# Prologue rework: third split parts of q and k on GpSimd, splat amplitude folded into the split, normalisation ahead of parameter preparation

A Trainium2 kernel in raw Bass, reviewed for correctness before it was run.

## The reference

~~~python
import numpy as np
import jax
import jax.numpy as jnp
def _softmax(x, axis=-1):
    return jax.nn.softmax(x, axis=axis)
def _gelu(x):
    return jax.nn.gelu(x, approximate=True)
def _silu(x):
    return jax.nn.silu(x)
def _sigmoid(x):
    return jax.nn.sigmoid(x)
def _layernorm(x, axis=-1, eps=1e-05):
    m = jnp.mean(x, axis=axis, keepdims=True)
    v = jnp.var(x, axis=axis, keepdims=True)
    return (x - m) / jnp.sqrt(v + eps)
def _scatter_add(tgt, idx, src, axis=0):
    return tgt.at[idx].add(src)
def _segment_sum(src, seg, n):
    return jax.ops.segment_sum(src, seg, n)
kernel_name = 'mk_prb_d1_jaxref_r8_17d34e'
def setup_inputs(seed: int=0):
    np.random.seed(seed)
    _w = jnp.asarray
    def _L0_attn_setup():
        import jax, jax.numpy as jnp
        import numpy as np
        H, NS = (16, 8)
        key = jax.random.key(seed)
        ks = jax.random.split(key, 8)
        B, S, Dm = (1, 256, 256)
        hd = Dm // H
        return {'hidden_states': jax.random.normal(ks[0], (B, S, Dm), jnp.float32), 'Wq': jax.random.normal(ks[1], (Dm, Dm), jnp.float32) * 0.02, 'Wk': jax.random.normal(ks[2], (Dm, Dm), jnp.float32) * 0.02, 'Wv': jax.random.normal(ks[3], (Dm, Dm), jnp.float32) * 0.02, 'Wo': jax.random.normal(ks[4], (Dm, Dm), jnp.float32) * 0.02, 'splat_positions': jax.random.normal(ks[5], (H, NS, hd), jnp.float32) * 0.02, 'splat_directions': jax.random.normal(ks[6], (H, NS, hd), jnp.float32) * 0.02, 'splat_log_scales': jnp.full((H, NS), np.float32(np.log(0.8)), jnp.float32), 'splat_log_amplitudes': jnp.full((H, NS), np.float32(-np.log(NS)), jnp.float32), 'directional_strength': jnp.float32(0.4), 'position_sensitivity': jnp.float32(0.3), 'gsa_strength': jnp.float32(-4.0)}
    _L0_attn_in = _L0_attn_setup()
    def _L0_ffn_setup():
        import jax, jax.numpy as jnp
        import numpy as np
        E = 16
        K = 2
        D = 256
        I = 176
        CAP = 128
        VOCAB = 16160
        key = jax.random.key(seed)
        ks = jax.random.split(key, 11)
        B, S = (4, 128)
        sd = 1.0 / np.sqrt(D)
        si = 1.0 / np.sqrt(I)
        return {'x': jax.random.normal(ks[0], (B, S, D), jnp.float32), 'input_ids': jax.random.randint(ks[1], (B, S), 0, VOCAB, dtype=jnp.int64), 'gate_w': jax.random.normal(ks[2], (E, D), jnp.float32) * sd, 'gate_b': jax.random.normal(ks[3], (E,), jnp.float32) * 0.01, 'W1': jax.random.normal(ks[4], (E, I, D), jnp.float32) * sd, 'W3': jax.random.normal(ks[5], (E, I, D), jnp.float32) * sd, 'W2': jax.random.normal(ks[6], (E, D, I), jnp.float32) * si, 'Ws1': jax.random.normal(ks[7], (I, D), jnp.float32) * sd, 'Ws3': jax.random.normal(ks[8], (I, D), jnp.float32) * sd, 'Ws2': jax.random.normal(ks[9], (D, I), jnp.float32) * si}
    _L0_ffn_in = _L0_ffn_setup()
    _d = {'L0_attn_hidden_states': _L0_attn_in['hidden_states'], 'L0_attn_Wq': _L0_attn_in['Wq'], 'L0_attn_Wk': _L0_attn_in['Wk'], 'L0_attn_Wv': _L0_attn_in['Wv'], 'L0_attn_Wo': _L0_attn_in['Wo'], 'L0_attn_splat_positions': _L0_attn_in['splat_positions'], 'L0_attn_splat_directions': _L0_attn_in['splat_directions'], 'L0_attn_splat_log_scales': _L0_attn_in['splat_log_scales'], 'L0_attn_splat_log_amplitudes': _L0_attn_in['splat_log_amplitudes'], 'L0_attn_directional_strength': _L0_attn_in['directional_strength'], 'L0_attn_position_sensitivity': _L0_attn_in['position_sensitivity'], 'L0_attn_gsa_strength': _L0_attn_in['gsa_strength'], 'L0_ffn_input_ids': _L0_ffn_in['input_ids'], 'L0_ffn_gate_w': _L0_ffn_in['gate_w'], 'L0_ffn_gate_b': _L0_ffn_in['gate_b'], 'L0_ffn_W1': _L0_ffn_in['W1'], 'L0_ffn_W3': _L0_ffn_in['W3'], 'L0_ffn_W2': _L0_ffn_in['W2'], 'L0_ffn_Ws1': _L0_ffn_in['Ws1'], 'L0_ffn_Ws3': _L0_ffn_in['Ws3'], 'L0_ffn_Ws2': _L0_ffn_in['Ws2']}
    _x0 = _d['L0_attn_hidden_states']
    _d['L0_attn_hidden_states'] = jax.random.normal(jax.random.fold_in(jax.random.key(seed), 1), (1, 1024, 256), dtype=_x0.dtype)
    del _x0
    return _d
def reference(L0_attn_hidden_states, L0_attn_Wq, L0_attn_Wk, L0_attn_Wv, L0_attn_Wo, L0_attn_splat_positions, L0_attn_splat_directions, L0_attn_splat_log_scales, L0_attn_splat_log_amplitudes, L0_attn_directional_strength, L0_attn_position_sensitivity, L0_attn_gsa_strength, L0_ffn_input_ids, L0_ffn_gate_w, L0_ffn_gate_b, L0_ffn_W1, L0_ffn_W3, L0_ffn_W2, L0_ffn_Ws1, L0_ffn_Ws3, L0_ffn_Ws2):
    def _L0_attn_ref(hidden_states, Wq, Wk, Wv, Wo, splat_positions, splat_directions, splat_log_scales, splat_log_amplitudes, directional_strength, position_sensitivity, gsa_strength):
        import jax, jax.numpy as jnp
        import numpy as np
        H, NS = (16, 8)
        B, S, Dm = hidden_states.shape
        Hn, Ns, hd = splat_positions.shape
        def heads(x):
            return x.reshape(B, S, Hn, hd).transpose(0, 2, 1, 3)
        q = heads(hidden_states @ Wq.T)
        k = heads(hidden_states @ Wk.T)
        v = heads(hidden_states @ Wv.T)
        scores = jnp.einsum('bhid,bhjd->bhij', q, k) / jnp.sqrt(jnp.float32(hd))
        mask = jnp.tril(jnp.ones((S, S), bool))
        neg = jnp.finfo(scores.dtype).min
        def out_proj(attn):
            o = jnp.einsum('bhij,bhjd->bhid', attn, v)
            return o.transpose(0, 2, 1, 3).reshape(B, S, Dm) @ Wo.T
        std_out = out_proj(jax.nn.softmax(jnp.where(mask, scores, neg), axis=-1))
        scales = jnp.exp(splat_log_scales)
        amps = jnp.exp(splat_log_amplitudes)
        dirn = splat_directions / (jnp.linalg.norm(splat_directions, axis=-1, keepdims=True) + 1e-08)
        def splat_feats(x):
            diff = x[:, :, :, None, :] - splat_positions[None, :, None, :, :]
            gauss = jnp.exp(-0.5 * jnp.sum(diff * diff, -1) / (scales ** 2)[None, :, None, :])
            dirp = jnp.tanh(jnp.einsum('bhsnd,hnd->bhsn', diff, dirn))
            return (gauss, dirp)
        qg, qd = splat_feats(q)
        kg, kd = splat_feats(k)
        amp_b = amps[None, :, None, :]
        splat_attn = jnp.einsum('bhin,bhjn->bhij', amp_b * qg, kg) + directional_strength * jnp.einsum('bhin,bhjn->bhij', amp_b * qg * qd, kg * kd)
        gsa_scores = scores + position_sensitivity * splat_attn
        gsa_out = out_proj(jax.nn.softmax(jnp.where(mask, gsa_scores, neg), axis=-1))
        blend = jnp.minimum(jnp.float32(0.03), jax.nn.sigmoid(gsa_strength) * 0.15)
        return (1.0 - blend) * std_out + blend * gsa_out
    def _L0_ffn_ref(x, input_ids, gate_w, gate_b, W1, W3, W2, Ws1, Ws3, Ws2):
        import jax, jax.numpy as jnp
        import numpy as np
        E = 16
        K = 2
        D = 256
        I = 176
        CAP = 128
        VOCAB = 16160
        shape = x.shape
        xt = x.reshape(-1, D)
        T = xt.shape[0]
        logits = xt.astype(jnp.float32) @ gate_w.astype(jnp.float32).T
        scores = jnp.sqrt(jax.nn.softplus(logits))
        _, idx = jax.lax.top_k(scores + gate_b, K)
        w = jnp.take_along_axis(scores, idx, axis=1)
        w = w / jnp.sum(w, axis=1, keepdims=True)
        e = idx.reshape(-1)
        onehot = jax.nn.one_hot(e, E, dtype=jnp.int32)
        pos = jnp.sum(onehot * (jnp.cumsum(onehot, axis=0) - 1), axis=1)
        valid = pos < CAP
        posc = jnp.where(valid, pos, 0)
        x_pairs = jnp.repeat(xt, K, axis=0)
        x_pairs = jnp.where(valid[:, None], x_pairs, 0.0)
        buf = jnp.zeros((E, CAP, D), xt.dtype).at[e, posc].add(x_pairs)
        g = jnp.einsum('ecd,eid->eci', buf, W1).astype(jnp.float32)
        u = jnp.einsum('ecd,eid->eci', buf, W3).astype(jnp.float32)
        h = (jax.nn.silu(g) * u).astype(xt.dtype)
        out = jnp.einsum('eci,edi->ecd', h, W2)
        y_pairs = out[e, posc] * (w.reshape(-1) * valid)[:, None]
        y = y_pairs.reshape(T, K, D).sum(axis=1)
        gs = jax.nn.silu((xt @ Ws1.T).astype(jnp.float32))
        us = (xt @ Ws3.T).astype(jnp.float32)
        shared = (gs * us).astype(xt.dtype) @ Ws2.T
        return (y + shared).astype(x.dtype).reshape(shape)
    x = L0_attn_hidden_states
    xn = _layernorm(x, axis=-1)
    x = x + _L0_attn_ref(xn, L0_attn_Wq, L0_attn_Wk, L0_attn_Wv, L0_attn_Wo, L0_attn_splat_positions, L0_attn_splat_directions, L0_attn_splat_log_scales, L0_attn_splat_log_amplitudes, L0_attn_directional_strength, L0_attn_position_sensitivity, L0_attn_gsa_strength) + _L0_ffn_ref(xn, L0_ffn_input_ids, L0_ffn_gate_w, L0_ffn_gate_b, L0_ffn_W1, L0_ffn_W3, L0_ffn_W2, L0_ffn_Ws1, L0_ffn_Ws3, L0_ffn_Ws2)
    return x
_drawn_inputs = setup_inputs
def setup_inputs(seed=0):
    import zlib
    import numpy as np
    out = dict(_drawn_inputs(seed))
    spreads = {'L0_attn_splat_log_scales': (-0.2231435477733612, 0.6),
     'L0_attn_splat_log_amplitudes': (-2.079441547393799, 0.6)}
    factors = {'L0_attn_Wq': 8.0,
     'L0_attn_Wk': 8.0,
     'L0_attn_Wv': 7.865,
     'L0_attn_Wo': 8.0,
     'L0_attn_splat_positions': 8.0,
     'L0_attn_splat_directions': 8.0,
     'L0_ffn_gate_b': 2.842}
    for name, (base, spread) in spreads.items():
        noise = np.random.default_rng([zlib.crc32(name.encode()), seed]).standard_normal(out[name].shape)
        drawn = base * np.exp(spread * noise) if base else spread * noise
        out[name] = jnp.asarray(drawn.astype(out[name].dtype))
    for name, factor in factors.items():
        out[name] = (out[name] * factor).astype(out[name].dtype)
    return out
~~~

## The kernel before

This version passed the check below.

Parts that the change does not touch are left out, as marked.

~~~python
from contextlib import ExitStack
import concourse.bass as bass
from concourse import mybir
def bass_splat_attention_moe_layer(nc, x, wqkvo, positions, directions, log_scales, log_amplitudes,
                                   strength, sensitivity, gsa_gate, gate_w, gate_b,
                                   w13, w2, ws13, ws2, out):
    f32, bf16, u32 = mybir.dt.float32, mybir.dt.bfloat16, mybir.dt.uint32
    ALU, ACT, AX = mybir.AluOpType, mybir.ActivationFunctionType, mybir.AxisListType
    T, D = x.shape
    P = 128
    NT = T // P
    KD = D // P
    H, NS, HD = 16, 8, 16
    E, I, CAP = 16, 176, 128
    I2 = I // 2
    CH = 512
    NC = T // CH
    TC = CH // P
    GH = 2
    NG = H // GH
    NH = NG // 2
    EG = E // NH
    SG = NT // NH
    SPL = 3
    RUNS = [(0, 0, 3, 0), (3, 0, 2, 1), (5, 0, 1, 2)]
    KR = HD * 6
    KS = KR + 2
    NEG = -1.0e30
    DUMP = E * CAP
    EPS = 1e-5
    xn_d = nc.dram_tensor("xn_scratch", (T, D), f32).ap()
    ids_d = nc.dram_tensor("ids_scratch", (DUMP + 2 * T, 1), u32).ap()
    ye_d = nc.dram_tensor("ye_scratch", (E * CAP, D), f32).ap()
    parts_d = [nc.dram_tensor(f"parts_scratch{n}", (H, SPL, HD, T), bf16).ap() for n in range(4)]
    ctx = ExitStack()
    with ctx:
        def sb(name, shape, dt):
            return ctx.enter_context(nc.sbuf_tensor(name, shape, dt))
        def sem(name):
            return ctx.enter_context(nc.semaphore(name))
# ... lines 41 to 51 left out
        split = sb("split", [P, 4, SPL, 2, T], bf16)
        sq = [split[:, 2 + s, :, :, :].rearrange("p b c t -> p (b c t)").bitcast(f32)[:, 0:KD * T]
              .rearrange("p (m t) -> p m t", m=KD) for s in range(2)]
        qkT = arena_p[:, :, :].rearrange("p (s m) t -> p s m t", s=2)
        feat = arena_o[:, :, :].rearrange("p (s m) t -> p s m t", s=2)
        probs = arena_p[:, :, :].rearrange("p (v s) (h n) -> p v s h n", v=2, h=GH)
        GW = GH * HD
        o_nat = arena_o[:, :, :].rearrange("p a t -> p (a t)")[:, 0:NT * (D + GW)].rearrange("p (n d) -> p n d", d=D + GW)
        oT = rest_
        gath = split[:, :, :, :, :].rearrange("p a b c t -> p (a b c t)").bitcast(f32)[:, 0:2 * NT * D] \
            .rearrange("p (k n d) -> p k n d", k=2, n=NT)
        w13_sb = sb("w13_sb", [P, EG, KD, 2 * I], f32)
# ... lines 64 to 73 left out
        recw = sb("recw", [P, TC, 4], f32)
        onv = sb("onv", [P, TC, 4, HD], f32)
        mx = sb("mx", [P, 2, GH, TC, 2], f32)
        mneg = sb("mneg", [P, 2, GH, TC], f32)
# ... lines 78 to 84 left out
        ones_b = sb("ones_b", [P, P], bf16)
        blockm = sb("blockm", [P, NS, HD], f32)
        iota_r = sb("iota_r", [P, NT, E], f32)
        iota_s = sb("iota_s", [P, NT, E], f32)
# ... lines 89 to 91 left out
        zero_i = sb("zero_i", [E, CAP], u32)
        pos = sb("pos", [P, HD], f32)
        dire = sb("dire", [P, HD], f32)
        par = sb("par", [P, 24], f32)
        (LS, LA, PS, DS, GG, IS2, AMP, NSQ, NRM, RN, PD, PP, BG, C1, C2, BD, HI2, EG_, B_, B1_, TMP, TMP2) = \
            [par[:, n:n + 1] for n in range(22)]
        tmp16 = sb("tmp16", [P, 4, HD], f32)
        gwide = pv_sb[:, 0:3 * P].rearrange("p (w c) -> p w c", w=3)
        gT = sb("gT", [P, 3, P], f32)
        blendw = sb("blendw", [P, 4], f32)
        stats = sb("stats", [P, NT, 6], f32)
        mv = sb("mv", [P, NT, 2], f32)
        vstd = sb("vstd", [P, 2, NT], f32)
        gw_sb = sb("gw_sb", [P, KD, E], f32)
        gb_sb = sb("gb_sb", [P, 1, E], f32)
# ... lines 107 to 114 left out
        ps = ctx.enter_context(nc.psum_tensor("ps", [P, 8, CH], f32))
        psb = ps[:, :, :].rearrange("p b n -> p (b n)").bitcast(bf16).rearrange("p (b n) -> p b n", b=8)
        par_in, wqk_in, wvo_in, gate_in, ws_in = (sem(n) for n in ("par_in", "wqk_in", "wvo_in", "gate_in", "ws_in"))
        consts = sem("consts")
        dve_step, pool_step = sem("dve_step"), sem("pool_step")
        x_in = [sem(f"x_in{n}") for n in range(NC)]
        pool_ids = sem("pool_ids")
        norm_ready, norm_root, var_ready, var_root = sem("norm_ready"), sem("norm_root"), sem("var_ready"), sem("var_root")
        xn_ready, par_exp, gw_ready, gate_dve, gate_act = (sem(n) for n in ("xn_ready", "par_exp", "gw_ready", "gate_dve", "gate_act"))
        ohs_ready, slots_ready, v_done = sem("ohs_ready"), sem("slots_ready"), sem("v_done")
        first_part, squares, features, parts_ready = sem("first_part"), sem("squares"), sem("features"), sem("parts_ready")
        pro_full = sem("pro_full")
        xn_out, ids0_out, ids_out, ids_in = sem("xn_out"), sem("ids0_out"), sem("ids_out"), sem("ids_in")
# ... lines 128 to 142 left out
        ident_ready, block_ready = sem("ident_ready"), sem("block_ready")
        second_rest, second_part = sem("second_rest"), sem("second_part")
        block = ctx.enter_context(nc.Block())
        PRO = [("xnT", (k, tq)) for tq in range(NC) for k in range(KD)]
# ... lines 147 to 153 left out
        READER = {"xnT": "act", "par": "dve", "gate": "dve", "proj": "act", "feat": "act", "cum": "dve", "v": "act"}
        PB = 5
        pro_act, pro_dve = sem("pro_act"), sem("pro_dve")
        reads = []
        for n, (kind, _) in enumerate(PRO):
            who = READER[kind]
            reads.append((pro_act if who == "act" else pro_dve, 1 + sum(READER[k] == who for k, _ in PRO[:n])))
        PAIRS = [(ic, 2 * p) for ic in range(NC) for p in range((ic + 1) * TC // 2)]
        NP = len(PAIRS)
        NSLOT = 4 * NP
        max0 = [("max2", (h,)) for h in range(GH)] + [("max", (h, it, 0)) for h in range(GH) for it in range(2, TC)]
        max1 = [("max", (h, it, pc)) for h in range(GH) for it in range(TC, NT) for pc in range(2)]
        def spread(tasks, first, last):
            return [(first + (last + 1 - first) * n // len(tasks), t) for n, t in enumerate(tasks)]
        def slotted(*lists):
            slots = [[] for _ in range(NSLOT)]
            for entries in lists:
                for at, t in entries:
                    slots[at].append(t)
            return slots
        EXPERT, SHARED = ("xT", "gu", "hT", "y"), ("gu", "hT", "y")
        own = [(1, ("oT", 1)), (9, ("oT", 0))]
# ... lines 176 to 185 left out
        END = [("oT", 1), ("rows", (1, 1)), ("out", (TC, 1)), ("out", (TC + 2, 1))]
        PRE = max0 + [("shift", 0)] + max1 + [("shift", 1)]
        AB = 3
        def banked(plan):
            return [t for slot in plan for t in slot if t[0] != "add"]
        NPRE, N1 = len(PRE), len(banked(PLAN1))
        assert NPRE % AB == 0 and N1 % AB == 0
        before2, at = {}, NPRE + NH * N1
        for g in range(NH, NG):
            before2[g] = at
            at += len(banked(PLAN2[g]))
        before2[NG] = at
        def place(g, task, phase):
            if phase == 0:
                n = PRE.index(task)
                return 5 + n % AB, n + 1
            if phase == 1:
                n = banked(PLAN1).index(task)
                return 5 + n % AB, g * N1 + (NPRE + n + 1)
            n = before2[g] + (END if g == NG else banked(PLAN2[g])).index(task)
            return 5 + n % AB, n + 1
        def shape_of(ic, jb):
            off = max(0, jb * P - ic * CH)
            return off, jb // TC == ic
        SPLIT_ORDER = [(0, 0), (1, 0), (0, 1), (1, 1), (2, 1), (2, 0), (3, 1), (3, 0)]
        def shape_of(ic, jb):
            off = max(0, jb * P - ic * CH)
            return off, jb // TC == ic
        @block.gpsimd
        def _(pool):
            steps = [0]
            def link(ins):
                steps[0] += 1
                ins.then_inc(pool_step, 1)
                pool.wait_ge(pool_step, steps[0])
            def select(t, op, fill, base, pattern, mult):
                return nc.gpsimd.affine_select(out=t, in_=t, compare_op=op, fill=fill, base=base,
                                               pattern=pattern, channel_multiplier=mult)
            nc.gpsimd.memset(blockm[:, :, :], 1.0)
            nc.gpsimd.memset(zero_i[:, :], 0)
            link(nc.gpsimd.memset(ident[:, :], 0.0))
            select(ident[:, :], ALU.not_equal, 1.0, 0, [[-1, P]], 1).then_inc(ident_ready, 1)
            pool.wait_ge(ident_ready, 1)
            for half in range(2):
                rows = blockm[64 * half:64 * half + 64, :, :]
                link(select(rows, ALU.is_ge, 0.0, 0, [[-NS, 8], [0, HD]], 1))
                ins = select(rows, ALU.is_ge, 0.0, NS - 1, [[NS, 8], [0, HD]], -1)
                ins.then_inc(block_ready, 1)
                pool.wait_ge(block_ready, half + 1)
            pool.dma_start(ids_d[0:DUMP, :].rearrange("(e c) o -> e (c o)", c=CAP), zero_i[:, :]).then_inc(ids0_out, 16)
            nc.gpsimd.iota(iota_i[:, :, :], [[T, 2], [P, NT]], base=DUMP, channel_multiplier=1)
            nc.gpsimd.iota(tok[:, :], [[P, NT]], base=0, channel_multiplier=1)
            nc.gpsimd.iota(iota_r[:, :, :], [[0, NT], [-1, E]], base=E, channel_multiplier=0,
                           allow_small_or_imprecise_dtypes=True)
            link(nc.gpsimd.iota(iota_s[:, :, :], [[0, NT], [CAP, E]], base=0, channel_multiplier=0,
                                allow_small_or_imprecise_dtypes=True))
            nc.gpsimd.tensor_copy(dump[:, :, :], iota_i[:, :, :])
            nc.gpsimd.memset(ident_b[:, :], 0.0)
            nc.gpsimd.memset(mask_t[:, :], 0.0)
            nc.gpsimd.memset(mask_n[:, :], 0.0)
            nc.gpsimd.memset(upper[:, :], 1.0)
            link(nc.gpsimd.memset(ones_b[:, :], 1.0))
            select(ident_b[:, :], ALU.not_equal, 1.0, 0, [[-1, P]], 1)
            select(mask_t[:, :], ALU.is_ge, NEG, 0, [[1, P]], -1)
            select(mask_n[:, :], ALU.is_ge, NEG, 0, [[-1, P]], 1)
            link(select(upper[:, :], ALU.is_gt, 0.0, 0, [[1, P]], -1))
            for n in range(4):
                link(nc.gpsimd.memset(stage[n][KR:KS, :, :, :], float(n % 2)))
            nc.gpsimd.memset(v_st[:, :, :, :, HD:], 1.0).then_inc(consts, 1)
            pool.wait_ge(ids0_out, 16)
            pool.wait_ge(slots_ready, 2)
            for k in range(2):
                for n in range(NT):
                    nc.gpsimd.indirect_dma_start(
                        out=ids_d[:, :], out_offset=bass.IndirectOffsetOnAxis(ap=sidx[:, k, n:n + 1], axis=0),
                        in_=tok[:, n:n + 1], in_offset=None).then_inc(ids_out, 16)
            pool.wait_ge(ids_out, 16 * 2 * NT)
            with nc.allow_non_contiguous_dma(reason="2,048 ids"):
                pool.dma_start(ids_sb[:, :], ids_d[0:DUMP, :].rearrange("(e c) o -> c (e o)", c=CAP)).then_inc(ids_in, 16)
            pool.wait_ge(ids_in, 16)
            pool.wait_ge(xn_out, 16)
            def values(g):
                src = v_all[:, :, bass.ds(g * (GH * HD), GH * HD)].rearrange("p n (h d) -> p n h d", h=GH)
                dst = v_st[:, bass.ds(g % 2, 1), :, :, 0:HD].rearrange("p o n h d -> p (o n) h d")
                nc.gpsimd.tensor_copy(dst, src).then_inc(v_ready, 1)
            def gather(g, f, first):
                if not first:
                    pool.wait_ge(aux_full, place(g - 1, ("xT", f), 1)[1])
                    pool.wait_ge(xe_in[f], 16 * g)
                nc.gpsimd.tensor_copy(ids_cur[:, f, :], ids_sb[:, bass.ds(g * EG + f, 1)]).then_inc(pool_ids, 1)
                pool.wait_ge(pool_ids, g * EG + (f + 1))
                pool.nop(nofuse=True)
                nc.gpsimd.indirect_dma_start(
                    out=xe[:, f, :], out_offset=None, in_=xn_d[:, :],
                    in_offset=bass.IndirectOffsetOnAxis(ap=ids_cur[:, f, :], axis=0)).then_inc(xe_in[f], 16)
            for f in range(EG):
                gather(0, f, True)
            pool.wait_ge(v_done, NT // 2)
            values(0)
            values(1)
            with pool.Fori(1, NH) as g:
                for f in range(EG):
                    gather(g, f, False)
                pool.wait_ge(acc_full, g * NC)
                values(g + 1)
            for f in range(EG):
                pool.wait_ge(ye_out[f], 16 * NH)
            for g in range(NH, NG - 1):
                for n in range({NH: NT}.get(g, 0)):
                    for k in range(2):
                        nc.gpsimd.indirect_dma_start(
                            out=gath[:, k, n, :], out_offset=None, in_=ye_d[:, :],
                            in_offset=bass.IndirectOffsetOnAxis(ap=gidx[:, k, n:n + 1], axis=0)).then_inc(gath_in[n], 16)
                    if n == 1:
                        pool.wait_ge(acc_full, g * NC)
                        values(g + 1)
                if g > NH:
                    pool.wait_ge(acc_full, g * NC)
                    values(g + 1)
        @block.sync
        def _(sp):
# ... lines 307 to 316 left out
            def parts_to_dram(at):
                n, m = SPLIT_ORDER[at]
                sp.wait_ge(parts_ready, at + 1)
                for s in range(SPL):
                    slot = s if n % 2 == 0 else SPL - 1 - s
                    if n < 2:
                        dst = parts_d[n][m * NS:(m + 1) * NS, slot, :, :]
                    else:
                        dst = parts_d[n][:, slot, m * NS:(m + 1) * NS, :]
                    sp.dma_start(dst, split[:, n, s, m, :]).then_inc(parts_out[at], 16)
            def load_rows(g, pr, n, done):
                for row, qp, num, kp in RUNS:
                    part = qp if n % 2 == 0 else kp
                    src = parts_d[n][bass.ds(g * GH, GH), part:part + num, :, :].rearrange("h s r t -> (s r) h t")
                    sp.dma_start(stage[n][row * HD:(row + num) * HD, pr, :, :], src).then_inc(done[pr], 16)
            def load_qk(g, pr):
                load_rows(g, pr, 0, qk_in)
# ... lines 334 to 392 left out
            for g in range(NH, NG):
                body(g, g % 2, 2)
            for g, n in ((NG - 1, 0), (NG - 1, 2), (NG, TC), (NG, TC + 2)):
                sp.wait_ge(aux_free, place(g, ("out", (n, 2 if n < TC else 1)), 2)[1])
                sp.dma_start(out[n * P:(n + 2) * P, :].rearrange("(n p) d -> p n d", p=P), acc[:, n:n + 2, :]).then_inc(y_out, 16)
            sp.wait_ge(y_out, 16 * 4)
        @block.scalar
        def _(act):
            A = nc.scalar.activation
            for dst, src in ((pos[:, :], positions), (dire[:, :], directions), (LS, log_scales), (LA, log_amplitudes)):
                act.dma_start(dst, src).then_inc(par_in, 16)
            for dst, src in ((PS, sensitivity), (DS, strength), (GG, gsa_gate)):
                act.dma_start(dst, src.to_broadcast((P, 1))).then_inc(par_in, 16)
            act.dma_start(gw_sb[:, :, :], gate_w.rearrange("(k p) e -> p k e", p=P)).then_inc(gate_in, 16)
            act.dma_start(gb_sb[:, 0, :], gate_b.to_broadcast((P, E))).then_inc(gate_in, 16)
            act.wait_ge(norm_ready, 1)
            A(NRM, NSQ, ACT.Sqrt).then_inc(norm_root, 1)
            act.wait_ge(var_ready, 1)
            A(vstd[:, 1, :], vstd[:, 0, :], ACT.Sqrt).then_inc(var_root, 1)
            def bank_ready(n):
                act.wait_ge(pro_full, n + 1)
                return ps[:, n % PB, :]
            def evacuate(n):
                kind, a = PRO[n]
                b = bank_ready(n)
                if kind == "xnT":
                    k, tq = a
                    A(xnT[:, k, tq * CH:(tq + 1) * CH], b, ACT.Copy).then_inc(pro_act, 1)
                elif kind == "proj":
                    s, m, tc = a
                    A(qkT[:, s, m, tc * CH:(tc + 1) * CH], b, ACT.Copy).then_inc(pro_act, 1)
                elif kind == "feat":
                    s, tc, w = a
                    A(feat[:, s, w, tc * CH:(tc + 1) * CH], b, ACT.Exp if w == 0 else ACT.Tanh,
                      bias=BG if w == 0 else BD).then_inc(pro_act, 1)
                else:
                    A(v_all[:, 2 * a:2 * a + 2, :].rearrange("p n d -> p (n d)"), b, ACT.Copy).then_inc(v_done, 1)
            def part0(at):
                n, m = SPLIT_ORDER[at]
                src = qkT[:, n, m, :] if n < 2 else feat[:, n - 2, m, :]
                if n < 2:
                    act.wait_ge(pro_act, reads[PRO.index(("proj", (n, m, 1)))][1])
                else:
                    act.wait_ge(features, n - 1)
                A(split[:, n, 0, m, :], src, ACT.Copy, scale=0.25 if n == 0 else 1.0).then_inc(first_part, 1)
            def part1(at):
                n, m = SPLIT_ORDER[at]
                act.wait_ge(second_rest, at + 1)
                A(split[:, n, 1, m, :], rest_[:, at % 2, :], ACT.Copy).then_inc(second_part, 1)
            def square(s, m):
                act.wait_ge(pro_act, reads[PRO.index(("proj", (s, m, 1)))][1])
                A(sq[s][:, m, :], qkT[:, s, m, :], ACT.Square).then_inc(squares, 1)
            tasks = [n for n, (k, _) in enumerate(PRO) if READER[k] == "act"]
            act.wait_ge(par_in, 16 * 7)
            A(IS2, LS, ACT.Exp, scale=-2.0)
            A(AMP, LA, ACT.Exp)
            A(EG_, GG, ACT.Exp, scale=-1.0).then_inc(par_exp, 1)
            for n in tasks[:6]:
                evacuate(n)
            part0(0)
            act.wait_ge(gate_dve, 1)
            A(g_[2][:, :, :], g_[1][:, :, :], ACT.Exp, scale=-1.0).then_inc(gate_act, 1)
            evacuate(tasks[6])
            act.wait_ge(gate_dve, 2)
            A(g_[4][:, :, :], g_[3][:, :, :], ACT.Ln).then_inc(gate_act, 1)
            evacuate(tasks[7])
            part0(1)
            act.wait_ge(gate_dve, 3)
            A(g_[10][:, :, :], g_[11][:, :, :], ACT.Sqrt).then_inc(gate_act, 1)
            part1(0)
            evacuate(tasks[8])
# ... lines 464 to 472 left out
            part0(3)
            act.wait_ge(gw_ready, 1)
            for n in tasks[12:16]:
                evacuate(n)
# ... lines 477 to 489 left out
            part1(7)
            act.wait_ge(parts_ready, 8)
            def body(g, plan, phase):
                for p, (ic, jb) in enumerate(PAIRS):
                    for turn in range(4):
                        var, s = divmod(turn, 2)
                        ready, done = (std_ready, std_exp) if var == 0 else (gsa_ready, gsa_exp)
                        off, _ = shape_of(ic, jb + s)
                        act.wait_ge(ready, g * (2 * NP) + (2 * p + s + 1))
                        A(probs[:, var, s, :, off:CH], ps[:, 1 + 2 * s:3 + 2 * s, off:CH], ACT.Exp).then_inc(done, 1)
                        for t in plan[4 * p + turn]:
                            if t[0] == "gu":
                                bank, count = place(g, t, phase)
                                act.wait_ge(aux_full, count)
                                A(th[:, :], ps[:, bank, 0:I], ACT.Tanh, scale=0.5).then_inc(th_ready, 1)
            with act.Fori(0, NH) as g:
                body(g, PLAN1, 1)
            for g in range(NH, NG):
                body(g, PLAN2[g], 2)
        @block.tensor
        def _(pe):
            M = nc.tensor.matmul
            pe.wait_ge(ident_ready, 1)
            def take(n):
                if n >= PB:
# ... lines 515 to 517 left out
                    pe.wait_ge(s, c)
                return ps[:, n % PB, :]
            for n, (kind, a) in enumerate(PRO):
                b = take(n)
# ... lines 522 to 572 left out
            def aux(g, t, phase, pr):
                kind, a = t
                if kind == "add":
                    return
                bank, count = place(g, t, phase)
                b = ps[:, bank, :]
# ... lines 579 to 670 left out
            def pv(g, pr, p, s):
# ... lines 672 to 678 left out
                for var in range(2):
                    for h in range(GH):
                        c = 2 * HD * (var * GH + h)
                        ins = M(ps[c:c + 2 * HD, 0, off:CH], v_st[:, pr, jb + s, h, :],
                                probs[:, var, s, h, off:CH], start=jb + s == 0, stop=end)
                if end:
# ... lines 685 to 722 left out
        def _(dve):
            V = nc.vector
            steps, base = [0], [0]
            def link(ins):
                steps[0] += 1
                ins.then_inc(dve_step, 1)
                dve.wait_ge(dve_step, base[0] + steps[0])
            def tt(out, a, b, op):
                return V.tensor_tensor(out, a, b, op)
            def rest_of(at):
                n, m = SPLIT_ORDER[at]
                src = qkT[:, n, m, :] if n < 2 else feat[:, n - 2, m, :]
                dve.wait_ge(first_part, at + 1)
                if at >= 2:
                    dve.wait_ge(parts_ready, at - 1)
                V.scalar_tensor_tensor(out=rest_[:, at % 2, :], in0=src, scalar=0.25 if n == 0 else 1.0,
                                       in1=split[:, n, 0, m, :], op0=ALU.mult, op1=ALU.subtract).then_inc(second_rest, 1)
            def third_of(at):
                n, m = SPLIT_ORDER[at]
                dve.wait_ge(second_rest, at + 1)
                dve.wait_ge(second_part, at + 1)
                tt(split[:, n, 2, m, :], rest_[:, at % 2, :], split[:, n, 1, m, :], ALU.subtract).then_inc(parts_ready, 1)
            dve.wait_ge(par_in, 16 * 7)
            tt(tmp16[:, 0, :], dire[:, :], dire[:, :], ALU.mult)
            link(tt(tmp16[:, 1, :], pos[:, :], pos[:, :], ALU.mult))
            V.reduce_sum(PP, tmp16[:, 1, :], AX.X)
            V.reduce_sum(NSQ, tmp16[:, 0, :], AX.X).then_inc(norm_ready, 1)
            for t in range(NT):
                dve.wait_ge(x_in[t // TC], 16)
                ins = V.bn_stats(stats[:, t, :], acc[:, t, :])
            link(ins)
            for t in range(NT):
                ins = V.bn_aggr(mv[:, t, :], stats[:, t, :])
            link(ins)
            V.tensor_scalar(vstd[:, 0, :], mv[:, :, 1], EPS, None, ALU.add).then_inc(var_ready, 1)
            dve.wait_ge(var_root, 1)
            link(V.reciprocal(vstd[:, 0, :], vstd[:, 1, :]))
            for t in range(NT):
                V.tensor_scalar(xn[:, t, :], acc[:, t, :], mv[:, t, 0:1], vstd[:, 0, t:t + 1],
                                ALU.subtract, ALU.mult).then_inc(xn_ready, 1)
            dve.wait_ge(norm_root, 1)
            dve.wait_ge(par_exp, 1)
            dve.wait_ge(block_ready, 2)
            link(V.tensor_scalar(TMP, NRM, 1e-8, None, ALU.add))
            link(V.reciprocal(RN, TMP))
            V.tensor_scalar(HI2, IS2, -0.5, None, ALU.mult)
            V.tensor_scalar(tmp16[:, 3, :], pos[:, :], IS2, None, ALU.mult)
            V.tensor_scalar(C1, AMP, PS, None, ALU.mult)
            V.tensor_scalar(B1_, EG_, 1.0, None, ALU.add)
            link(V.tensor_scalar(tmp16[:, 2, :], dire[:, :], RN, None, ALU.mult))
            V.tensor_scalar(C2, C1, DS, None, ALU.mult)
            V.tensor_scalar(BG, HI2, PP, None, ALU.mult)
            V.reciprocal(B_, B1_)
            V.tensor_scalar(gwide[:, 0, :], blockm[:, :, :].rearrange("p h d -> p (h d)"), HI2, None, ALU.mult)
            tt(gwide[:, 1, :].rearrange("p (h d) -> p h d", d=HD), blockm[:, :, :],
               tmp16[:, 3:4, :].to_broadcast((P, NS, HD)), ALU.mult)
            tt(gwide[:, 2, :].rearrange("p (h d) -> p h d", d=HD), blockm[:, :, :],
               tmp16[:, 2:3, :].to_broadcast((P, NS, HD)), ALU.mult)
            link(tt(tmp16[:, 0, :], pos[:, :], tmp16[:, 2, :], ALU.mult))
            V.tensor_scalar(blendw[:, 2:3], B_, 0.15, 0.03, ALU.mult, ALU.min)
            link(V.reduce_sum(PD, tmp16[:, 0, :], AX.X))
            V.tensor_scalar(blendw[:, 3:4], blendw[:, 2:3], 1.0, None, ALU.mult)
            V.tensor_scalar(blendw[:, 0:1], blendw[:, 2:3], -1.0, 1.0, ALU.mult, ALU.add)
            V.tensor_scalar(blendw[:, 1:2], blendw[:, 2:3], -1.0, 1.0, ALU.mult, ALU.add)
            V.tensor_scalar(BD, PD, -1.0, None, ALU.mult).then_inc(gw_ready, 1)
            n = PRO.index(("gate", 0))
            flat = ps[:, n % PB, 0:NT * E].rearrange("p (n e) -> p n e", e=E)
            G = [g[:, :, :] for g in g_]
            R = [r_[:, n, :] for n in range(16)]
            def row(r):
                return r.unsqueeze(2).to_broadcast((P, NT, E))
            rest_of(0)
            dve.wait_ge(pro_full, n + 1)
            V.tensor_copy(G[0], flat).then_inc(pro_dve, 1)
            dve.wait_ge(pro_dve, 1)
            V.scalar_tensor_tensor(out=G[1], in0=G[0], scalar=-1.0, in1=G[0], op0=ALU.mult, op1=ALU.max).then_inc(gate_dve, 1)
            V.tensor_scalar(G[5], G[0], 0.0, None, ALU.max)
            dve.wait_ge(gate_act, 1)
            V.tensor_scalar(G[3], G[2], 1.0, None, ALU.add).then_inc(gate_dve, 1)
            dve.wait_ge(gate_dve, 2)
            link(V.tensor_scalar(G[6], G[3], -1.0, None, ALU.add))
            link(V.tensor_scalar(G[7], G[6], 0.0, None, ALU.is_equal))
            link(tt(G[6], G[6], G[7], ALU.add))
            V.reciprocal(G[8], G[6])
# ... lines 807 to 814 left out
            V.tensor_copy(gT[:, :, :].rearrange("p w c -> p (w c)"), ps[:, PRO.index(("par", 0)) % PB, 0:3 * P]).then_inc(pro_dve, 1)
            dve.wait_ge(gate_act, 3)
            link(tt(G[11], G[10], gb_sb[:, :, :].to_broadcast((P, NT, E)), ALU.add))
            choose, score, oh = G[11], G[10], [G[2], G[5]]
            dve.wait_ge(consts, 1)
            for k in range(2):
                link(V.reduce_max(R[0], choose, AX.X))
                link(tt(G[1], choose, row(R[0]), ALU.is_ge))
                link(tt(G[1], G[1], iota_r[:, :, :], ALU.mult))
                link(V.reduce_max(R[1], G[1], AX.X))
                link(tt(oh[k], G[1], row(R[1]), ALU.is_equal))
                if k == 0:
                    link(V.scalar_tensor_tensor(out=choose, in0=oh[0], scalar=NEG, in1=choose, op0=ALU.mult, op1=ALU.add))
                link(tt(G[1], oh[k], score, ALU.mult))
                link(V.reduce_sum(R[2 + k], G[1], AX.X))
                if k == 0:
                    third_of(0)
            tt(ohs[:, :, :], oh[0], oh[1], ALU.add).then_inc(ohs_ready, 1)
            link(tt(R[4], R[2], R[3], ALU.add))
            link(V.reciprocal(R[5], R[4]))
            def slots():
                n = PRO.index(("cum", 0))
                dve.wait_ge(pro_full, n + 1)
                V.tensor_copy(G[7], ps[:, n % PB, 0:NT * E].rearrange("p (n e) -> p n e", e=E)).then_inc(pro_dve, 1)
                dve.wait_ge(pro_dve, 3)
                link(tt(G[8], G[7], iota_s[:, :, :], ALU.add))
                for k in range(2):
                    tt(G[9], oh[k], G[7], ALU.mult)
                    link(tt(G[1], oh[k], G[8], ALU.mult))
                    V.reduce_sum(R[6], G[9], AX.X)
                    link(V.reduce_sum(R[7], G[1], AX.X))
                    link(V.tensor_scalar(R[8], R[6], float(CAP), None, ALU.is_lt))
                    tt(R[9], R[2 + k], R[5], ALU.mult)
                    tt(R[10], R[7], R[8], ALU.mult)
                    link(tt(R[11], R[7], dump[:, k, :], ALU.subtract))
                    tt(pairw[:, k, :], R[9], R[8], ALU.mult)
                    V.tensor_copy(gidx[:, k, :], R[10])
                    link(tt(R[12], R[11], R[8], ALU.mult))
                    link(tt(R[13], R[12], dump[:, k, :], ALU.add))
                    V.tensor_copy(sidx[:, k, :], R[13]).then_inc(slots_ready, 1)
            third_of(1)
            rest_of(2)
            rest_of(3)
            slots()
            third_of(2)
            third_of(3)
            for s in range(2):
                dve.wait_ge(pro_act, reads[PRO.index(("feat", (s, 1, 1)))][1])
                gs, dr = feat[:, s, 0, :], feat[:, s, 1, :]
                if s == 0:
                    link(V.scalar_tensor_tensor(out=dr, in0=gs, scalar=C2, in1=dr, op0=ALU.mult, op1=ALU.mult))
                    V.tensor_scalar(gs, gs, C1, None, ALU.mult).then_inc(features, 1)
                else:
                    tt(dr, gs, dr, ALU.mult).then_inc(features, 1)
                rest_of(4 + 2 * s)
                rest_of(5 + 2 * s)
                third_of(4 + 2 * s)
                third_of(5 + 2 * s)
            V.memset(mx[:, :, :, :, :], 0.0).then_inc(acc_free, 1)
            dve.wait_ge(acc_free, 1)
            def aux(g, t, phase):
                kind, a = t
                if kind == "add":
                    k, n = a
                    dve.wait_ge(gath_in[n], 32)
                    link(V.scalar_tensor_tensor(out=acc[:, n, :], in0=gath[:, k, n, :], scalar=pairw[:, k, n:n + 1],
                                                in1=acc[:, n, :], op0=ALU.mult, op1=ALU.add))
                    return
                bank, count = place(g, t, phase)
                b = ps[:, bank, :]
                dve.wait_ge(aux_full, count)
                if kind == "max2":
                    V.reduce_max(mx[:, 0, a[0], 0, 0:1], b[:, 0:P], AX.X)
                    V.reduce_max(mx[:, 0, a[0], 1, 0:1], b[:, P:3 * P], AX.X).then_inc(aux_free, 1)
                elif kind == "max":
                    h, it, pc = a
                    n0, n1 = pc * CH, min((it + 1) * P, (pc + 1) * CH)
                    V.reduce_max(mx[:, it // TC, h, it % TC, pc:pc + 1], b[:, 0:n1 - n0], AX.X).then_inc(aux_free, 1)
                    if t == max0[-1] or t == max1[-1]:
                        ic = it // TC
                        dve.wait_ge(aux_free, count)
                        if ic == 0:
                            link(V.tensor_scalar(mneg[:, 0, :, :], mx[:, 0, :, :, 0], -1.0, None, ALU.mult))
                        else:
                            link(tt(mneg[:, 1, :, :], mx[:, 1, :, :, 0], mx[:, 1, :, :, 1], ALU.max))
                            link(V.tensor_scalar(mneg[:, 0, :, :], mneg[:, 1, :, :], -1.0, None, ALU.mult))
                        m32 = mneg[:, 0, :, :].rearrange("p h n -> p (h n)")
                        link(V.tensor_copy(mhl[:, ic, 0, :], m32))
                        tt(mhl[:, ic, 1, :], m32, mhl[:, ic, 0, :], ALU.subtract).then_inc(mhl_ready, 1)
                elif kind == "shift":
                    if phase:
# ... lines 906 to 925 left out
                elif kind == "oT":
                    o4 = b[:, :].rearrange("p (n v c) -> p n v c", n=TC, v=4)
                    link(V.reciprocal(rec[:, :, :], o4[:, :, :, HD]))
                    link(tt(recw[:, :, :], rec[:, :, :], blendw[:, :].unsqueeze(1).to_broadcast((P, TC, 4)), ALU.mult))
                    tt(onv[:, :, :, :], o4[:, :, :, 0:HD], recw[:, :, :].unsqueeze(3).to_broadcast((P, TC, 4, HD)), ALU.mult).then_inc(aux_free, 1)
                    dve.wait_ge(aux_free, count)
                    col = g * GW if a == 1 else g * GW + GW
# ... lines 933 to 958 left out
            LINKS = sum({"gu": 1, "oT": 2}.get(t[0], 0) + (2 if t == max0[-1] else 3 if t == max1[-1] else 0) for t in banked(PLAN1))
# ... lines 960 to 967 left out
            for t in END:
                aux(NG, t, 2)
    return nc
_INS = ["x", "wqkvo", "positions", "directions", "log_scales", "log_amplitudes", "strength", "sensitivity",
        "gsa_gate", "gate_w", "gate_b", "w13", "w2", "ws13", "ws2"]
def kernel(**inputs):
# ... lines 974 to 977 left out
    def a(name):
        return np.asarray(inputs[name])
    def c(v):
        return np.ascontiguousarray(v)
    x = a("L0_attn_hidden_states")
    w = [a("L0_attn_" + n) for n in ("Wq", "Wk", "Wv", "Wo")]
# ... lines 984 to 1003 left out
    for name in _INS:
        v = c(laid[name])
        arrays[f"in_{name}_dram"] = v
        args.append(nc.dram_tensor(f"in_{name}_dram", v.shape, mb.dt.from_np(v.dtype), kind="ExternalInput").ap())
    out = nc.dram_tensor("out_dram", (x.shape[1], x.shape[2]), mb.dt.from_np(x.dtype), kind="ExternalOutput").ap()
    bass_splat_attention_moe_layer(nc, *args, out)
    r = run(nc, [arrays], core_ids=[0])
    return r.results[0]["out_dram"].reshape(x.shape)
~~~

## The change

The prologue splits q, k and the splat features into three bf16 parts, and VectorE carries most of that chain. The change gives the third part of the four q/k halves to the idle GpSimd engine. It also applies the amplitude `C1` while the Gaussian feature is split, which saves a VectorE pass over that feature. LayerNorm statistics and `xn` now come before the parameter arithmetic, with the two ScalarE square roots swapped to match, so that TensorE can start its transposes sooner.

~~~diff
--- before.py
+++ after.py
@@ -206,8 +206,10 @@
             return 5 + n % AB, n + 1
         def shape_of(ic, jb):
             off = max(0, jb * P - ic * CH)
             return off, jb // TC == ic
+        def factor(n, m):
+            return HD ** -0.5 if n == 0 else C1 if (n, m) == (2, 0) else 1.0
         SPLIT_ORDER = [(0, 0), (1, 0), (0, 1), (1, 1), (2, 1), (2, 0), (3, 1), (3, 0)]
         def shape_of(ic, jb):
             off = max(0, jb * P - ic * CH)
             return off, jb // TC == ic
@@ -251,8 +253,14 @@
             link(select(upper[:, :], ALU.is_gt, 0.0, 0, [[1, P]], -1))
             for n in range(4):
                 link(nc.gpsimd.memset(stage[n][KR:KS, :, :, :], float(n % 2)))
             nc.gpsimd.memset(v_st[:, :, :, :, HD:], 1.0).then_inc(consts, 1)
+            for at in range(4):
+                n, m = SPLIT_ORDER[at]
+                pool.wait_ge(second_rest, at + 1)
+                pool.wait_ge(second_part, at + 1)
+                nc.gpsimd.tensor_tensor(split[:, n, 2, m, :], rest_[:, at % 2, :], split[:, n, 1, m, :],
+                                        ALU.subtract).then_inc(parts_ready, 1)
             pool.wait_ge(ids0_out, 16)
             pool.wait_ge(slots_ready, 2)
             for k in range(2):
                 for n in range(NT):
@@ -404,12 +412,12 @@
             for dst, src in ((PS, sensitivity), (DS, strength), (GG, gsa_gate)):
                 act.dma_start(dst, src.to_broadcast((P, 1))).then_inc(par_in, 16)
             act.dma_start(gw_sb[:, :, :], gate_w.rearrange("(k p) e -> p k e", p=P)).then_inc(gate_in, 16)
             act.dma_start(gb_sb[:, 0, :], gate_b.to_broadcast((P, E))).then_inc(gate_in, 16)
+            act.wait_ge(var_ready, 1)
+            A(vstd[:, 1, :], vstd[:, 0, :], ACT.Sqrt).then_inc(var_root, 1)
             act.wait_ge(norm_ready, 1)
             A(NRM, NSQ, ACT.Sqrt).then_inc(norm_root, 1)
-            act.wait_ge(var_ready, 1)
-            A(vstd[:, 1, :], vstd[:, 0, :], ACT.Sqrt).then_inc(var_root, 1)
             def bank_ready(n):
                 act.wait_ge(pro_full, n + 1)
                 return ps[:, n % PB, :]
             def evacuate(n):
@@ -433,9 +441,9 @@
                 if n < 2:
                     act.wait_ge(pro_act, reads[PRO.index(("proj", (n, m, 1)))][1])
                 else:
                     act.wait_ge(features, n - 1)
-                A(split[:, n, 0, m, :], src, ACT.Copy, scale=0.25 if n == 0 else 1.0).then_inc(first_part, 1)
+                A(split[:, n, 0, m, :], src, ACT.Copy, scale=factor(n, m)).then_inc(first_part, 1)
             def part1(at):
                 n, m = SPLIT_ORDER[at]
                 act.wait_ge(second_rest, at + 1)
                 A(split[:, n, 1, m, :], rest_[:, at % 2, :], ACT.Copy).then_inc(second_part, 1)
@@ -734,20 +742,15 @@
                 src = qkT[:, n, m, :] if n < 2 else feat[:, n - 2, m, :]
                 dve.wait_ge(first_part, at + 1)
                 if at >= 2:
                     dve.wait_ge(parts_ready, at - 1)
-                V.scalar_tensor_tensor(out=rest_[:, at % 2, :], in0=src, scalar=0.25 if n == 0 else 1.0,
+                V.scalar_tensor_tensor(out=rest_[:, at % 2, :], in0=src, scalar=factor(n, m),
                                        in1=split[:, n, 0, m, :], op0=ALU.mult, op1=ALU.subtract).then_inc(second_rest, 1)
             def third_of(at):
                 n, m = SPLIT_ORDER[at]
                 dve.wait_ge(second_rest, at + 1)
                 dve.wait_ge(second_part, at + 1)
                 tt(split[:, n, 2, m, :], rest_[:, at % 2, :], split[:, n, 1, m, :], ALU.subtract).then_inc(parts_ready, 1)
-            dve.wait_ge(par_in, 16 * 7)
-            tt(tmp16[:, 0, :], dire[:, :], dire[:, :], ALU.mult)
-            link(tt(tmp16[:, 1, :], pos[:, :], pos[:, :], ALU.mult))
-            V.reduce_sum(PP, tmp16[:, 1, :], AX.X)
-            V.reduce_sum(NSQ, tmp16[:, 0, :], AX.X).then_inc(norm_ready, 1)
             for t in range(NT):
                 dve.wait_ge(x_in[t // TC], 16)
                 ins = V.bn_stats(stats[:, t, :], acc[:, t, :])
             link(ins)
@@ -759,8 +762,13 @@
             link(V.reciprocal(vstd[:, 0, :], vstd[:, 1, :]))
             for t in range(NT):
                 V.tensor_scalar(xn[:, t, :], acc[:, t, :], mv[:, t, 0:1], vstd[:, 0, t:t + 1],
                                 ALU.subtract, ALU.mult).then_inc(xn_ready, 1)
+            dve.wait_ge(par_in, 16 * 7)
+            tt(tmp16[:, 0, :], dire[:, :], dire[:, :], ALU.mult)
+            link(tt(tmp16[:, 1, :], pos[:, :], pos[:, :], ALU.mult))
+            V.reduce_sum(PP, tmp16[:, 1, :], AX.X)
+            V.reduce_sum(NSQ, tmp16[:, 0, :], AX.X).then_inc(norm_ready, 1)
             dve.wait_ge(norm_root, 1)
             dve.wait_ge(par_exp, 1)
             dve.wait_ge(block_ready, 2)
             link(V.tensor_scalar(TMP, NRM, 1e-8, None, ALU.add))
@@ -826,10 +834,8 @@
                 if k == 0:
                     link(V.scalar_tensor_tensor(out=choose, in0=oh[0], scalar=NEG, in1=choose, op0=ALU.mult, op1=ALU.add))
                 link(tt(G[1], oh[k], score, ALU.mult))
                 link(V.reduce_sum(R[2 + k], G[1], AX.X))
-                if k == 0:
-                    third_of(0)
             tt(ohs[:, :, :], oh[0], oh[1], ALU.add).then_inc(ohs_ready, 1)
             link(tt(R[4], R[2], R[3], ALU.add))
             link(V.reciprocal(R[5], R[4]))
             def slots():
@@ -851,20 +857,16 @@
                     V.tensor_copy(gidx[:, k, :], R[10])
                     link(tt(R[12], R[11], R[8], ALU.mult))
                     link(tt(R[13], R[12], dump[:, k, :], ALU.add))
                     V.tensor_copy(sidx[:, k, :], R[13]).then_inc(slots_ready, 1)
-            third_of(1)
             rest_of(2)
             rest_of(3)
             slots()
-            third_of(2)
-            third_of(3)
             for s in range(2):
                 dve.wait_ge(pro_act, reads[PRO.index(("feat", (s, 1, 1)))][1])
                 gs, dr = feat[:, s, 0, :], feat[:, s, 1, :]
                 if s == 0:
-                    link(V.scalar_tensor_tensor(out=dr, in0=gs, scalar=C2, in1=dr, op0=ALU.mult, op1=ALU.mult))
-                    V.tensor_scalar(gs, gs, C1, None, ALU.mult).then_inc(features, 1)
+                    V.scalar_tensor_tensor(out=dr, in0=gs, scalar=C2, in1=dr, op0=ALU.mult, op1=ALU.mult).then_inc(features, 1)
                 else:
                     tt(dr, gs, dr, ALU.mult).then_inc(features, 1)
                 rest_of(4 + 2 * s)
                 rest_of(5 + 2 * s)
~~~

## The check

The check is the build for the chip, then a run in the instruction-level simulator with its race detector on. The run must end, and the outputs must be finite and agree with the reference within bounds. The ways it can end:

A. it passes
B. a data race: two accesses to the same memory (SBUF, PSUM or DRAM) that nothing orders, a PSUM bank conflict among them
C. a semaphore race: a wait that different increments can meet, or an increment or clear that is not ordered with a wait and can change what the wait sees
D. deadlock or hang: instructions wait on each other for ever, whether the build finds the cycle, the simulator stops, or the run times out
E. NaN or inf turns up in an output or on the way
F. wrong values: finite, but they differ from the reference by more than the check allows
G. a read of memory that was never written or still holds another tile's data, or an access out of bounds
H. the build refuses the kernel: no space, an operand or instruction that the hardware rules do not allow, or a check of the builder such as low-precision accumulation
I. the chip stops the program with an error

## The review, before the run

**`parts_ready` now has two producers; this place deserves the least trust.** GpSimd increments it for `at` 0..3 and VectorE for 4..7. SP waits for `at + 1`, so a VectorE increment landing before GpSimd's fourth would release a store too early.
- VectorE runs `rest_of(4)`, `rest_of(5)`, `third_of(4)` in that order.
- `rest_of` holds `dve.wait_ge(parts_ready, at - 1)`, so `rest_of(5)` waits for 4. Only the four GpSimd increments can supply that count.
- VectorE's first increment, to 5, therefore comes after all of GpSimd's. The total stays 8, as `act.wait_ge(parts_ready, 8)` needs.

**`rest_` double buffer.**
- GpSimd reads `rest_[:, at % 2, :]` after `second_rest` and `second_part` reach `at + 1`.
- VectorE rewrites the slot in `rest_of(at + 2)` after `parts_ready >= at + 1`. For `at` = 0, 1, 2, 3 the rewriters 2, 3, 4, 5 wait for 1, 2, 3, 4.
- ScalarE's read of the same slot in `part1` is covered through `second_part`, which GpSimd waited on before incrementing.

**`split`.**
- GpSimd writes only `split[:, 0..1, 2, m, :]`. The `sq` aliases lie in `split[:, 2..3]`, so PE's operands are not touched.
- SP's reads of parts 0 and 1 are ordered through ScalarE's `second_part`, then GpSimd, then `parts_ready`.
- `features` now fires sooner, but still after `pro_act` for `("feat", (s, 1, 1))`. Reuse of `sq` by `part0(4)` keeps its old guard.

**Deadlock over the new GpSimd work.**
- Up to `consts`, GpSimd waits only on its own semaphores, so VectorE's waits on `consts` and `block_ready` are met first.
- The new loop needs `rest_of(0..3)` and `part1(0..3)`. `rest_of(2)` and `rest_of(3)` need third parts 0 and 1, the dependency that existed before.
- `slots()` follows `rest_of(3)` on VectorE, and GpSimd waits for `slots_ready` after its thirds. No visible prologue step of ScalarE or VectorE needs the later ids, gathers or `values`.

**Reordered roots.** VectorE now signals `var_ready`, waits for `var_root`, writes `xn`, then signals `norm_ready` and waits for `norm_root`. ScalarE waits in the same order. Swapping only one side would have hung.

**Parameter scratch.** The `tmp16` products are still followed by `link` before the reductions. `PP` completes before `NSQ` on the same engine, and the `norm_root` wait plus later links cover its use in `BG`. The later rewrite of `tmp16[:, 0, :]` follows that wait too.

**`C1` fold.**
- Before, `dr` became `gs * C2 * dr` with unscaled `gs`, and then `gs` was multiplied by `C1`. The new code uses the same unscaled `gs` for `dr`.
- `(2, 0)` is `feat[:, 0, 0, :]`, exactly that `gs`. Both `part0` and `rest_of` call `factor`, so part 0 and the residual use the same scale. Parts 1 and 2 derive from the residual and need none.
- The other s = 0 half, `(2, 1)`, and both n = 3 halves keep 1.0. `HD ** -0.5` is exactly 0.25.
- `C1` is written and linked before `gw_ready`. ScalarE waits for `gw_ready` and `features` before `part0(5)`.
- The removed `link` guarded the in-place write to `gs`, which no longer exists. `rest_of(4)` reads `dr` only after `first_part`, which follows `features`.

**Operands.**
- `C1` is a [P, 1] fp32 pointer. The Trainium skill's "ScalarE: Activation LUTs" page allows scale as a per-partition pointer. A builder restriction specific to `Copy` is the small remaining doubt.
- GpSimd's `tensor_tensor` reads fp32 and bf16 from SBUF, never PSUM, and writes bf16. The "GPSIMD Engine Reference" page of the Trainium skill says its ordinary elementwise path computes in fp32.
- All operands start at partition 0, and each core works on its own partitions.

**Counts.** `features` still gets two increments and `second_rest` eight. `dve_step` targets come from `steps[0]` as it runs, so one link fewer shifts nothing. `LINKS` counts loop tasks only.

Chances: A 87%, B 4%, C 2%, D 2%, E 0.5%, F 1.5%, G 0.5%, H 2%, I 0.5%.

Forecast: A.

## The result

The version passed the check.

## Which parts matter

Each of these was run through the same check:

- the change without its part at lines 255 to 411 (from `pool.wait_ge(ids0_out, 16)`) of the kernel before: deadlocked ("DeadlockException: Deadlock detected! / simulate(): machine quiescent with 61 timeline(s) still parked — deadlock: /   core 0 I-104: parked on SemWait { wait: SyncWait { sync_type: semaphore, id: 121, ant_name: Some("slots_ready"), wait_mode: sem_ge_imm, wait_value: Some(2), wait_reg: None }, receive_overhead_ns: 8 }")
- the change without its part at lines 437 to 738 (from `A(split[:, n, 0, m, :], src, ACT.Copy, scale=0.25 if n == 0 else 1.0).`) of the kernel before: passed the check
- the change without its part at lines 745 to 763 (from `dve.wait_ge(par_in, 16 * 7)`) of the kernel before: passed the check

## Why

The version passed, so the orders below held in that run. The three runs with a part left out settle less than they first seem to.

**Two producers of `parts_ready`.** GpSimd gives the increments for `at` 0 to 3, VectorE those for 4 to 7. On VectorE, `rest_of(5)` stands before `third_of(4)` and waits with `dve.wait_ge(parts_ready, at - 1)`, which is 4. Only GpSimd can supply those four. VectorE therefore never raises the count while a GpSimd third part is open, and SP's `sp.wait_ge(parts_ready, at + 1)` always means the right part. Moving `third_of(4)` ahead of `rest_of(5)` would leave a guard of only 3. VectorE's increment could then stand in for GpSimd's fourth, and SP could store an unfinished part (not run).

**The two slots of `rest_`.** GpSimd reads slot `at % 2`. VectorE rewrites it in `rest_of(at + 2)`, which waits for `parts_ready >= at + 1`. ScalarE's read of the slot ends before `second_part`, for which GpSimd waits first.

**The two square roots.** VectorE now signals `var_ready`, waits for `var_root`, writes `xn`, and only then signals `norm_ready`. ScalarE must take the variance root first, and it does.

The first left-out run removes two things together: GpSimd's third parts and ScalarE's new root order. By the code, ScalarE in that version stands at `act.wait_ge(norm_ready, 1)`, ahead of its `var_root` increment. VectorE stands at `dve.wait_ge(var_root, 1)`, ahead of its `norm_ready` increment. Each waits for the other.

`slots()` comes much later on VectorE, so GpSimd stays parked on `slots_ready` at 2, as the message says. The missing third parts would park it there too: `rest_of(2)` needs `parts_ready` at 1, and it precedes `slots()`. The message does not separate the two causes.

The third left-out run keeps VectorE's old order with ScalarE's new one, and it passed. VectorE then signals `norm_ready` early, and ScalarE simply finds it set later.

**The amplitude fold.** `factor(n, m)` returns `C1` only for `(2, 0)`, the half `feat[:, 0, 0, :]`. Both `part0` and `rest_of` use it, so the first part and its residual carry the same scale. `dr` still takes the unscaled `gs`.

The second left-out run put the old constants back in both places, while the pass `V.tensor_scalar(gs, gs, C1, None, ALU.mult)` stayed removed. `C1` was then never applied to that feature, yet the check passed. The check did not notice that the factor was missing.

The reference suggests why. A `gsa_strength` of -4 gives a blend of about 0.0027. A q component has a spread near 2.56, so 16 squares sum to about 105. With scales below 1, the Gaussian is typically under exp(-50). These are estimates, not tool output.

**Not settled.** The correctness of the fold rests on reading alone. The omitted lines hide where ScalarE issues several of its `part0` and `part1` calls. That this order runs through is known only from the pass. No run isolates GpSimd's third parts.

## On a chip

The pass says nothing of speed: the "SBUF — State Buffer" page of the Trainium skill says a VectorE instruction with two SBUF inputs contends with a GpSimd instruction that reads SBUF, so the moved subtractions may hold up VectorE's own. The skill's "GPSIMD Engine Reference" warns that consecutive GpSimd instructions do not order its cores against each other; here every operand spans the same partitions, so by the code each core works on its own rows. Nothing shown reports a run on a chip.

## The review in hindsight

The forecast was right. The deciding step was the remark that `rest_of(5)` "waits for 4. Only the four GpSimd increments can supply that count", which closes the place where the change makes two engines raise the same semaphore.

One statement is wrong: "Swapping only one side would have hung." The run without the part at lines 745 to 763 has only ScalarE's order swapped, and it passed. With VectorE signalling `norm_ready` first and `var_ready` second, neither wait on ScalarE depends on the other root. Only the opposite half-swap closes a cycle. Walking both combinations would have shown the difference.

The reasoning on `factor` was sound as a reading of the code, but the review did not ask whether the check could notice an error there. The gate of -4 and the size of the Gaussian exponent stand in the reference, and estimates from them suggest that a wrong `C1` could pass.

## What to carry to other kernels

When a second engine takes over the first part of the increments of a counted semaphore that is waited on count by count, look for the wait that keeps the new owner's last increment ahead of the old owner's first. When two request-and-reply pairs between engines are reordered, trace each half-swap separately: here one passed, and the other closes a cycle. A pass does not confirm a scale that the inputs make invisible; work out how much a wrong factor would move the output before counting the pass as evidence for it.
